# A change to a kernel

A Trainium2 kernel in raw Bass. Each change is traced through the code before it is run; then its result is given, and at the end why.

## The inputs

From the reference program:

~~~python
kernel_name = 'mk_cond_seq_d2_seqx_r4_63f1ce'
~~~

The reference program's inputs, by name, type and shape:

~~~text
x: float32 [64, 64, 256]
cond_256: float32 [64, 64]
L0_cond_attn_gamma_w: float32 [256, 64]
L0_cond_attn_beta_w: float32 [256, 64]
L0_cond_W_q: float32 [256, 256]
L0_cond_W_k: float32 [256, 256]
L0_cond_W_v: float32 [256, 256]
L0_cond_W_o: float32 [256, 256]
L0_cond_attn_alpha_w: float32 [256, 64]
L0_cond_ffn_gamma_w: float32 [256, 64]
L0_cond_ffn_beta_w: float32 [256, 64]
L0_cond_gate_w: float32 [1024, 256]
L0_cond_hidden_w: float32 [1024, 256]
L0_cond_out_w: float32 [256, 1024]
L0_cond_out_b: float32 [256]
L0_cond_ffn_alpha_w: float32 [256, 64]
L1_cond_weight: float32 [256]
L1_cond_bias: float32 [256]
L1_cond_lin_w: float32 [256, 64]
L1_cond_lin_b: float32 [256]
~~~

## The kernel

This version passes the check below. Parts that the changes do not touch are left out, as marked.

~~~python
from contextlib import ExitStack
import numpy as np
import concourse.bass as bass
from concourse import mybir
F32, F32R, BF16, I32 = mybir.dt.float32, mybir.dt.float32r, mybir.dt.bfloat16, mybir.dt.int32
ALU, ACT, AX = mybir.AluOpType, mybir.ActivationFunctionType, mybir.AxisListType
P = 128
B, L, D = 64, 64, 256
HEADS, DH = 16, 16
DT = 64
HID = 4 * D
KD = D // P
SEQ = 8
TOK = SEQ * L
GROUPS = B // SEQ
TT = TOK // P
G = 2
J = 4
CH = HID // P
SCALE = (HEADS / D) ** 0.5
EPS_RMS, EPS_LN = 1e-6, 1e-5
NEWTON = 3
# ... lines 23 to 29 stand in the diff
ZEROED = 1
HALF = TOK // 2
FIRST_DEN, FIRST_O, FIRST_PROJ = (7, 4), (6, 5), 0
FIRST_ORDER = tuple((h, part) for part in range(2) for h in range(2))
CUT_ON_DVE = (5,)
# ... lines 35 to 43 left out
C_END = C_SEL + G * SEQ * 2
# ... lines 45 to 56 left out
def build(nc, x, xT, condT, tabT, linT, linb, lnw, lnb, wqkT, wvT, woT, ghT, outT, outb_dram,
          consts, out):
    with ExitStack() as ctx:
        def sb(name, shape, dt=F32):
            return ctx.enter_context(nc.sbuf_tensor(name, shape, dt))
        def sem(name):
            return ctx.enter_context(nc.semaphore(name))
        cst = sb("cst", [P, C_END])
        sel = sb("sel", [P, G * SEQ, P], BF16)
        identb = sb("identb", [P, 64], BF16)
        wqk = sb("wqk", [P, 2, KD, 2 * D], F32R)
# ... lines 68 to 85 left out
        pt = sb("pt", [P, SEQ, J, L])
        x2n = sb("x2n", [P, TT, D])
        work_c = sb("work_c", [P, 2, TOK])
        x2g = sb("x2g", [P, KD, TOK])
        os_ = sb("os", [P, 2, G, TOK], F32R)
        x2 = sb("x2", [P, TT, D])
# ... lines 92 to 97 left out
        row_af = sb("row_af", [P, TT, D])
# ... lines 99 to 106 left out
        banks = ctx.enter_context(nc.psum_tensor("banks", [P, 8, 512], F32))
        rows_dram = nc.dram_tensor("rows_dram", [B, 4, D], F32, kind="Internal").ap()
        rs_dram = nc.dram_tensor("rs_dram", [GROUPS, TOK], F32, kind="Internal").ap()
        ident = cst[:, C_ID:C_ID + P]
        setup_area = pt[0:DT].rearrange("p b j q -> p (b j q)")
# ... lines 112 to 118 left out
        v_kept, v_swapped = (a[:, :, :].rearrange("p k n -> p (k n)") for a in (xn, work_c))
        max_t = banks[:, 6, :].bitcast(BF16)[:, 0:L]
        ld_tables, ld_lin, ld_x, ld_xt, ld_rs, ld_res, ld_aa, ld_af, ld_b, ld_shift = map(
            sem, ("ld_tables", "ld_lin", "ld_x", "ld_xt", "ld_rs", "ld_res", "ld_aa", "ld_af", "ld_b", "ld_shift"))
        ld_stage = [sem("ld_stage%d" % n) for n in range(9)]
        out_stored, rows_stored, rs_stored = map(sem, ("out_stored", "rows_stored", "rs_stored"))
        zeroed, selectors_ready = sem("zeroed"), sem("selectors_ready")
        tables_mm, rows_mm, tables_ready, identb_ready, setup_dve, setup_act, setup_pool = map(
            sem, ("tables_mm", "rows_mm", "tables_ready", "identb_ready", "setup_dve", "setup_act", "setup_pool"))
        stage_hi, stage_lo = sem("stage_hi"), sem("stage_lo")
        k_mm, q_mm, v_mm, s_mm, mt_mm, st_mm, den_mm, o_mm, xt_mm, op_mm, x2t_mm, gate_mm, hidden_mm, out_mm = map(
            sem, ("k_mm", "q_mm", "v_mm", "s_mm", "mt_mm", "st_mm", "den_mm", "o_mm", "xt_mm", "op_mm", "x2t_mm",
                  "gate_mm", "hidden_mm", "out_mm"))
        x0_steps, x0_hi, x0_lo = map(sem, ("x0_steps", "x0_hi", "x0_lo"))
        qpair_ready, ld_linw = sem("qpair_ready"), sem("ld_linw")
        k_ready, q_ready, v_out, v_moved, v_ready, max_ready, negmax_ready, p_ready = map(
            sem, ("k_ready", "q_ready", "v_out", "v_moved", "v_ready", "max_ready", "negmax_ready", "p_ready"))
        nt1_set, x_stats, norm1_steps, xs_scaled, xn_gamma, xn_scaled, xn_beta, xs_hi, xs_lo = map(
            sem, ("nt1_set", "x_stats", "norm1_steps", "xs_scaled", "xn_gamma", "xn_scaled", "xn_beta", "xs_hi", "xs_lo"))
        o_steps, o_hi, o_lo, x2_steps, x2_stats, norm2_steps, x2n_scaled = map(
            sem, ("o_steps", "o_hi", "o_lo", "x2_steps", "x2_stats", "norm2_steps", "x2n_scaled"))
        x2_gamma, x2_beta, x2s_hi, x2s_lo = map(sem, ("x2_gamma", "x2_beta", "x2s_hi", "x2s_lo"))
        first_beta = sem("first_beta")
        tanh_ready, h_steps, h_hi, h_lo = map(sem, ("tanh_ready", "h_steps", "h_hi", "h_lo"))
        x2_kept, x3_steps, ln_stats, ln_mean, ln_scaled, final_steps = map(
# ... lines 144 to 150 stand in the diff
        W = KD * TOK
        stage = (flat(x2n), flat(x2g)[:, 0:W // 2], flat(x2g)[:, W // 2:W], flat(x2), flat(act_t), flat(x2c),
                 flat(row_af), flat(row_b), flat(x2c))
        def ktiles(a):
            return a.rearrange("(k p) n -> p k n", p=P)
        chunks = [(ktiles(w), parts[:, 0], parts[:, 1]) for w, parts in ((wqkT, wqk), (wvT, wv), (woT, wo))]
        EARLY = len(chunks)
        for k in range(KD):
            for h in range(2):
                cols = slice(HID * h, HID * h + HID)
                chunks.append((ktiles(ghT)[:, k, cols], gh[:, 0, k, cols], gh[:, 1, k, cols]))
        for h in range(2):
            cs = slice(CH // 2 * h, CH // 2 * h + CH // 2)
            chunks.append((ktiles(outT)[:, cs], wout[:, 0, cs], wout[:, 1, cs]))
        def stage_view(n):
            shape = chunks[n][1].shape
            return stage[n] if len(shape) == 2 else stage[n].rearrange("p (a n) -> p a n", a=shape[1])
        def later(g):
            return not isinstance(g, int) or g > 0
        def is_last(g):
            return isinstance(g, int) and g == GROUPS - 1
        def rowed(g):
            return not isinstance(g, int) or g > 1
        def half_slot(a, n):
            s = n % 4
            return a[:, s // 2, ..., HALF * (s % 2):HALF * (s % 2) + HALF]
        def half_base(n):
# ... lines 178 to 183 stand in the diff
            return (4, 6, 4, 2)[n] if later(g) else 2 - 2 * (n // 2)
        def quarter(part):
            return slice(HALF * part, HALF * part + HALF)
        def bank_of_proj(g):
            return 6 if later(g) else FIRST_PROJ
        def bank_of_q(g):
            return 4 if later(g) else 0
        def bank_of_v(g):
            if not later(g):
                return 6
            return 2 if rowed(g) else 0
        def bank_of_k(g):
            return 4 if rowed(g) or not later(g) else 2
# ... lines 197 to 211 left out
        passes = [(k, a, b) for a, b in ((0, 0), (1, 0), (0, 1)) for k in range(KD)]
        RS = 1 + 3 * NEWTON
        XS, LS = TT + 1, 2 * TT + 1
        N2 = 1 + RS
        X2, X3, FS = 4, 2, 2
        block = ctx.enter_context(nc.Block())
        @block.sync
        def _(sp):
            def load_stage(n):
                if n == 8:
                    sp.wait_ge(stage_lo, 6)
                sp.dma_start(stage_view(n), chunks[n][0]).then_inc(ld_stage[n], 16)
# ... lines 224 to 239 left out
            def load_rs(g):
                sp.wait_ge(rs_stored, 16 * g - 16)
                sp.dma_start(rs_row[:, :], rs_in[g].to_broadcast([P, TOK])).then_inc(ld_rs, 16)
# ... lines 243 to 246 left out
            def load_rows(dst, r, g, done):
                for b in range(2):
                    sp.dma_start(dst[64 * b:64 * b + 64, :, :],
                                 rows_v[r][g][b:b + 1].to_broadcast([L, TT, D])).then_inc(done, 16)
            def load_aa(g):
                load_rows(row_aa, R_AA, g, ld_aa)
            def load_af(f):
                if later(f):
                    sp.wait_ge(x3_steps, X3 * f)
# ... lines 256 to 260 left out
            def load_shift(f):
                if later(f):
                    sp.wait_ge(final_steps, FS * f + (FS if is_last(f) else 0))
                load_rows(shift, R_SHIFT, f, ld_shift)
            def move_v(g):
                sp.wait_ge(v_out, 2 * g + 1)
                for e in range(2):
                    sp.dma_start(v_swapped[64 * e:64 * e + 64], v_kept[64 - 64 * e:128 - 64 * e])\
# ... lines 269 to 294 left out
            load_stage(8)
            move_v(1)
            def step(i, first=False):
                load_x(i + 1)
                load_res(i)
                load_aa(i)
                if first:
                    sp.wait_ge(stage_lo, 7)
                load_af(i - 1)
                if first:
                    sp.wait_ge(stage_lo, 8)
                    load_b(0)
                load_xt(i + 1)
                if first:
                    sp.wait_ge(setup_pool, SETUP_SHIFT)
# ... lines 310 to 342 left out
        def _(pe):
            mm = nc.tensor.matmul
            def warm_up(operand, n, bank=1):
                for _ in range(n):
                    mm(banks[:, bank, :], operand[:, 0:P], operand, start=True, stop=True)
            def setup_tables(names):
                pe.wait_ge(ld_tables, LD_TABLE)
                for i, t in enumerate(names):
# ... lines 351 to 361 left out
            def transpose_x(g):
                pe.wait_ge(xs_scaled, 2 * g + 1)
                if later(g):
                    pe.wait_ge(k_ready, 4)
                steps = [(t, k) for t in range(TT) for k in range(KD)]
                for n, (t, k) in enumerate(steps):
                    if not later(g) and n == len(steps) // 2:
                        pe.wait_ge(xs_scaled, 2)
# ... lines 370 to 379 stand in the diff
                            pe.wait_ge(stage_lo, 1)
                        if b and m == ms[0]:
# ... lines 382 to 388 stand in the diff
                    pe.wait_ge(xs_hi, g + 1)
                else:
                    pe.wait_ge(stage_hi, 1)
                    pe.wait_ge(x0_hi, 1)
                project_qk(g, 1, 4, k_mm)
            def q_proj(g):
                if rowed(g):
                    pe.wait_ge(k_ready, 4 * g + 4)
                elif not later(g):
                    pe.wait_ge(tables_ready, 3)
                project_qk(g, 0, bank_of_q(g), q_mm)
            def v_proj(g):
                base = bank_of_v(g)
                if not later(g):
                    pe.wait_ge(stage_hi, 2)
                    pe.wait_ge(stage_lo, 2)
                elif not isinstance(g, int) or g > 1:
                    pe.wait_ge(h_steps, 2 * CH * (g - 1))
# ... lines 407 to 414 stand in the diff
                        last = mm(banks[:, base + t // 2, D * (t % 2):D * (t % 2) + D],
# ... lines 416 to 422 stand in the diff
                    if n == 0:
                        pe.wait_ge(q_ready, 2)
                    if n == 1:
                        pe.wait_ge(q_ready, 4)
# ... lines 427 to 436 left out
                if n == 0:
                    pe.wait_ge(k_ready, 4 * g + 2)
                h, base = n // 2, bank_of_s(g, n)
                for i in range(4):
                    b = 4 * (n % 2) + i
                    for half in range(2):
                        r = slice(64 * half, 64 * half + 64)
                        last = mm(banks[:, base + half, 2 * L * i:2 * L * i + 2 * L], qpar[r, h, b],
                                  kpair[r, h, :, L * b:L * b + L], start=True, stop=True)
                last.then_inc(s_mm, 1)
            def transpose_max(g):
                if not later(g):
                    pe.wait_ge(v_out, 1)
                for half in range(2):
                    for e in range(2):
                        r = slice(64 * e, 64 * e + 64)
                        rows = slice(64 * half + 32 * e, 64 * half + 32 * e + 32)
                        last = nc.tensor.transpose(max_t[rows, :], smax[r, half], identb[r, :])
                last.then_inc(mt_mm, 1)
            def score_region(base, i, half):
                return banks[:, base + half, 2 * L * i:2 * L * i + 2 * L]
            def add_max(g, n, start):
                h, base = n // 2, bank_of_st(g, n)
# ... lines 460 to 475 left out
            def wait_for_scores(g):
                pe.wait_ge(negmax_ready, g + 1)
                pe.wait_ge(qpair_ready, 4 * g + 4)
                pe.wait_ge(k_ready, 4 * g + 4)
            def first_scores(m):
                h, part = FIRST_ORDER[m]
                n = 2 * h + part
                if m == 0:
                    pe.wait_ge(selectors_ready, 1)
                    wait_for_scores(0)
                elif m >= 2:
                    pe.wait_ge(p_ready, m - 1)
                products(0, n, True)
                add_max(0, n, False).then_inc(st_mm, 1)
            def scores(g, h):
                if h == 0:
                    wait_for_scores(g)
                else:
                    fed = 3 if is_last(g) else 5
                    pe.wait_ge(p_ready, 4 * g + 1)
                    pe.wait_ge(h_steps, 2 * CH * (g - 1) + 2 * fed)
# ... lines 497 to 500 left out
            def attend(g, h):
# ... lines 502 to 507 left out
                for j in range(J):
                    last = mm(banks[32 * j:32 * j + 32, den_bank, :], cst[:, C_BLK:C_BLK + 32], pt[:, :, j, :],
                              start=True, stop=True)
                last.then_inc(den_mm, 1)
                for b in range(SEQ):
                    for j in range(J):
                        last = mm(banks[32 * j:32 * j + 32, o_bank, L * b:L * b + L], vblk[:, b, J * h + j],
                                  pt[:, b, j, :], start=True, stop=True)
                last.then_inc(o_mm, 1)
            def first_sums(m):
                h, part = FIRST_ORDER[m]
                pe.wait_ge(p_ready, m + 1)
                if part:
                    pe.wait_ge(recip_first, h + 1)
                elif h:
# ... lines 523 to 529 stand in the diff
                if m == 0:
                    pe.wait_ge(v_ready, 4)
                if part:
                    pe.wait_ge(o_steps, h + 1)
                for b in range(4):
# ... lines 535 to 541 stand in the diff
                    for n in ns:
                        k, a, b = passes[n]
                        last = mm(banks[:, bank_of_proj(g) + t // 2, D * (t % 2):D * (t % 2) + D],
                                  os_[:, b, k, P * t:P * t + P], wo[:, a, k, :],
                                  start=(n == 0 and t % 2 == 0), stop=(n == 5 and t % 2 == 1))
# ... lines 547 to 562 stand in the diff
                tile(1, range(4))
                pe.wait_ge(o_lo, 2 * g + 2)
                tile(0, range(4, 6))
                tile(1, range(4, 6)).then_inc(op_mm, 1)
                tile(2, range(6))
                tile(3, range(6)).then_inc(op_mm, 1)
            def transpose_x2(g):
                for t in range(TT):
                    pe.wait_ge(x2n_scaled, TT * g + t + 1)
                    for k in range(KD):
                        last = nc.tensor.transpose(banks[:, 6 + k, P * t:P * t + P],
                                                   x2n[:, t, P * k:P * k + P], ident)
                        if t == TT - 1:
                            last.then_inc(x2t_mm, 1)
            def gate_hidden(f, c, alternate=False):
                base, back = (2 + 2 * (c % 2), 2) if alternate else (2, 1)
                if c == 0:
                    if not later(f):
                        pe.wait_ge(stage_lo, EARLY + 4)
                    if not alternate:
                        pe.wait_ge(v_out, 2 * f + 2)
# ... lines 584 to 589 stand in the diff
                for part, n in steps:
                    k, a, b = passes[n]
                    if c >= back and part and n == 0:
                        pe.wait_ge(h_steps, 2 * CH * f + 2 * (c - back) + 2)
                    if c == 0 and part == 0 and n == 1:
# ... lines 595 to 602 left out
            def ffn_out(f, c):
                if c == 0 and later(f):
                    pe.wait_ge(x3_steps, X3 * f)
                if c == 0 and not is_last(f):
                    pe.wait_ge(v_out, 2 * (f + 1) + 1)
                if not later(f) and c % (CH // 2) == 0:
                    pe.wait_ge(stage_lo, EARLY + 5 + c // (CH // 2))
                pe.wait_ge(h_hi, CH * f + c + 1)
                for a, b in ((0, 0), (1, 0), (0, 1)):
                    if b:
                        pe.wait_ge(h_lo, CH * f + c + 1)
                    for t in range(TT):
                        last = mm(banks[:, t // 2, D * (t % 2):D * (t % 2) + D], hs[:, c % 2, b, P * t:P * t + P],
                                  wout[:, a, c, :], start=(c == 0 and a == b and t % 2 == 0),
                                  stop=(c == CH - 1 and b == 1 and t % 2 == 1))
                last.then_inc(out_mm, 1)
            def gate_hidden_half(g, blocks):
# ... lines 620 to 623 left out
                for n, part, i in steps:
                    base, half, c = half_base(n), n // CH, n % CH
                    if i == 0 and n >= LAG:
                        pe.wait_ge(h_steps, 2 * CH * g + 2 * (n - LAG) + part + 1)
                    elif i == 0 and n > 0 and part == 0:
                        pe.wait_ge(h_steps, 2 * CH * g - 2 * (2 - n))
                    k, a, b = passes[i]
# ... lines 631 to 633 left out
                    last = mm(banks[:, base + part, 0:HALF], gh[:, a, k, w:w + P],
                              x2s[:, b, k, HALF * half:HALF * half + HALF], start=(i == 0), stop=(i == 5))
                    if i == 5:
                        last.then_inc((gate_mm, hidden_mm)[part], 1)
            def ffn_out_half(g, n):
                half, c = n // CH, n % CH
                h = half_slot(hs, n)
                if n == 0:
                    pe.wait_ge(x3_steps, X3 * g)
                pe.wait_ge(h_hi, CH * g + n + 1)
                for a, b in ((0, 0), (1, 0), (0, 1)):
                    if b:
                        pe.wait_ge(h_lo, CH * g + n + 1)
                    for t in range(2):
                        last = mm(banks[:, half, D * t:D * t + D], h[:, b, P * t:P * t + P], wout[:, a, c, :],
                                  start=(c == 0 and a == b and t == 0), stop=(c == CH - 1 and b == 1 and t == 1))
                last.then_inc(out_mm, 1)
            def head(g):
                if rowed(g):
                    k_proj(g)
# ... lines 654 to 666 stand in the diff
                v_proj(0)
                scores_for_max(0, 0)
                scores_for_max(0, 1)
                scores_for_max(0, 2)
                pe.wait_ge(v_out, 1)
                warm_up(wqk[:, 0, 0], WARM_LAST_MAX, 7)
                scores_for_max(0, 3)
                transpose_x(1)
                warm_up(wqk[:, 0, 0], WARM_MAX, 7)
                pe.wait_ge(max_ready, 4)
                pe.wait_ge(identb_ready, 2)
                transpose_max(0)
# ... lines 679 to 692 stand in the diff
                f = g - 1
# ... lines 694 to 701 stand in the diff
                scores_for_max(g, 3)
                gate_hidden(f, 2)
                pe.wait_ge(max_ready, 4 * g + 4)
                ffn_out(f, 1)
# ... lines 706 to 722 left out
            def last(g):
# ... lines 724 to 727 left out
                v_rest(g)
# ... lines 729 to 777 left out
        def _(act):
            def cut_hi(n):
                act.wait_ge(ld_stage[n], 16)
                nc.scalar.activation(chunks[n][1], stage_view(n), ACT.Copy).then_inc(stage_hi, 1)
            def setup_identity():
                act.wait_ge(ld_tables, LD_TABLE)
                for e in range(2):
                    nc.scalar.activation(identb[64 * e:64 * e + 64, :], ident[64 * e:64 * e + 64, 64 * e:64 * e + 64],
                                         ACT.Copy).then_inc(identb_ready, 1)
            def x0_split():
                for k, done in ((0, x0_hi), (1, xs_hi)):
                    act.wait_ge(x0_steps, 2 * k + 2)
                    nc.scalar.activation(xs[:, 0, k], xn[:, k, :], ACT.Copy).then_inc(done, 1)
            def xs_split(g):
                act.wait_ge(xn_beta, g)
                nc.scalar.activation(xs[:, 0], xn[:, :, :], ACT.Copy).then_inc(xs_hi, 1)
# ... lines 794 to 796 left out
            def pair_k(g, js):
                act.wait_ge(k_mm, g + 1)
                for j in js:
                    nc.scalar.activation(kpair[:, :, j, :], banks[:, bank_of_k(g):bank_of_k(g) + 2, :], ACT.Copy,
                                         scale=cst[:, C_PAIR + j:C_PAIR + j + 1]).then_inc(k_ready, 1)
            def par_k(g):
                base = bank_of_k(g)
                for e in range(2):
                    nc.scalar.activation(kpar[:, :, :, e, :], by_seq(banks[:, base:base + 2, :]), ACT.Copy,
                                         scale=cst[:, C_PAR + e:C_PAR + e + 1]).then_inc(k_ready, 1)
            def pair_q(g):
                base = bank_of_q(g)
                act.wait_ge(q_mm, g + 1)
                for h in (1, 0):
                    if h == 0:
                        act.wait_ge(q_ready, 4 * g + 2)
# ... lines 813 to 822 stand in the diff
                base = -(V_EARLY // 2) if rest else bank_of_v(g)
                src = banks[:, base + tiles[0] // 2:base + tiles[-1] // 2 + 1, :].rearrange("p k n -> p (k n)")
                skip = D * (tiles[0] % 2)
                nc.scalar.activation(v_kept[:, D * tiles[0]:D * (tiles[-1] + 1)], src[:, skip:skip + D * len(tiles)],
                                     ACT.Copy).then_inc(v_out, 1)
            def place_v(g, src, same):
                by_tile = vblk[:, :, :, :, :].rearrange("p (t s) j e d -> p t s j e d", s=2)
                v = src.rearrange("p (t j e d) -> p t j e d", t=TT, e=2, d=DH)
                for e in range(2):
                    r = slice(64 * e, 64 * e + 64)
                    nc.scalar.activation(by_tile[r, :, e if same else 1 - e, :, e, :], v[r, :, :, e, :], ACT.Copy)\
                        .then_inc(v_ready, 1)
            def place_v_kept(g):
                act.wait_ge(v_out, 2 * g + 1)
                place_v(g, v_kept, True)
# ... lines 838 to 840 left out
            def tanh(f, c, base=2):
                act.wait_ge(gate_mm, CH * f + c + 1)
                if c >= 2 or later(f):
                    act.wait_ge(h_lo, CH * f + c - 1)
                nc.scalar.activation(act_t[:, c % 2, :], banks[:, base, :], ACT.Tanh, scale=0.5)\
                    .then_inc(tanh_ready, 1)
            def hidden_hi(f, c):
                act.wait_ge(h_steps, 2 * CH * f + 2 * c + 2)
                if c >= 2 or later(f):
                    act.wait_ge(out_mm, CH * f + c - 1)
                nc.scalar.activation(hs[:, c % 2, 0, :], act_t[:, c % 2, :], ACT.Copy).then_inc(h_hi, 1)
            def first_exp(m):
# ... lines 853 to 866 stand in the diff
                act.wait_ge(o_steps, 4 * g + 2 * h + 2)
                nc.scalar.activation(os_[:, 0, h, :], work_c[:, 1, :], ACT.Copy).then_inc(o_hi, 1)
            def first_o_split(m):
                h, part = FIRST_ORDER[m]
                act.wait_ge(o_steps, m + 1)
                nc.scalar.activation(os_[:, 0, h, quarter(part)], work_c[:, 1, quarter(h)], ACT.Copy)\
                    .then_inc(o_hi if part else o_hi_first, 1)
            def x2_split(g):
                for k in range(KD):
                    if later(g):
# ... lines 877 to 879 left out
                    nc.scalar.activation(x2s[:, 0, k], x2g[:, k, :], ACT.Copy).then_inc(x2s_hi, 1)
# ... lines 881 to 886 left out
            def feed_half(g, n):
                a = half_slot(act_t, n)
                free = CH * g + n - 3 if n >= 4 else CH * g - 1 + n // 2
                act.wait_ge(gate_mm, CH * g + n + 1)
                act.wait_ge(h_lo, free)
                nc.scalar.activation(a, banks[:, half_base(n), 0:HALF], ACT.Tanh, scale=0.5).then_inc(tanh_ready, 1)
                act.wait_ge(h_steps, 2 * CH * g + 2 * n + 2)
                act.wait_ge(out_mm, free)
                nc.scalar.activation(half_slot(hs, n)[:, 0, :], a, ACT.Copy).then_inc(h_hi, 1)
            def feed(f, c, base=2):
                tanh(f, c, base)
# ... lines 898 to 907 stand in the diff
                cut_hi(0)
                cut_hi(1)
                setup_identity()
                x0_split()
                nc.scalar.activation(sel[:, :, :].rearrange("p c (e k) -> p (c e) k", e=2),
                                     cst[:, C_SEL:C_SEL + 2 * G * SEQ].unsqueeze(2).to_broadcast([P, 2 * G * SEQ, L]),
                                     ACT.Copy).then_inc(selectors_ready, 1)
# ... lines 915 to 920 left out
                keep_v(0)
                par_k(0)
                act.wait_ge(zeroed, ZEROED)
                place_v_kept(0)
                cut_hi(4)
# ... lines 926 to 943 stand in the diff
                if not later(f):
                    cut_hi(8)
                feed(f, 2)
                place_v_swapped(g)
# ... lines 948 to 964 left out
            def last(g):
                f = g - 1
                feed(f, 0)
                keep_v(g, rest=True)
# ... lines 969 to 989 left out
                act.wait_ge(hidden_mm, CH * g)
# ... lines 991 to 1007 left out
        def _(dve):
# ... lines 1009 to 1041 left out
            def square_sum(x, scratch, total, done):
                V.tensor_tensor_reduce(out=scratch, in0=x, in1=x, scale=1.0, scalar=0.0, op0=ALU.mult, op1=ALU.add,
                                       accum_out=total).then_inc(done, 1)
# ... lines 1045 to 1076 left out
            def x0_split():
                for k, hi, n, lo in ((0, x0_hi, 1, x0_lo), (1, xs_hi, 1, xs_lo)):
                    dve.wait_ge(hi, n)
                    V.tensor_tensor(xs[:, 1, k], xn[:, k, :], xs[:, 0, k].bitcast(F32), ALU.subtract).then_inc(lo, 1)
            def q_out(g):
                base = bank_of_q(g)
                dve.wait_ge(q_mm, g + 1)
# ... lines 1084 to 1100 left out
            def normalise(g, h):
# ... lines 1102 to 1110 left out
                if h:
                    dve.wait_ge(o_hi, 2 * g + 1)
                    dve.wait_ge(o_lo, 2 * g + 1)
# ... lines 1114 to 1124 left out
            def first_product(m):
                h, part = FIRST_ORDER[m]
                dve.wait_ge(recip_first, m + 1)
                if part:
                    dve.wait_ge(o_mm, h + 1)
                    dve.wait_ge(o_hi_first, h + 1)
                    dve.wait_ge(o_lo_first, h + 1)
                else:
                    dve.wait_ge(o_first, h + 1)
                V.tensor_tensor(work_c[:, 1, quarter(h)], banks[:, FIRST_O[h], quarter(part)],
                                work_c[:, 0, quarter(h)], ALU.mult).then_inc(o_steps, 1)
            def cut_hi(n):
                dve.wait_ge(ld_stage[n], 16)
                V.tensor_copy(chunks[n][1], stage_view(n)).then_inc(stage_hi_dve, 1)
# ... lines 1139 to 1145 left out
            def residual1_half(g, half):
                tiles = slice(2 * half, 2 * half + 2)
                dve.wait_ge(op_mm, 2 * g + half + 1)
                o = banks[:, bank_of_proj(g) + half, :].rearrange("p (t n) -> p t n", t=2)
                V.tensor_tensor(o, o, row_aa[:, tiles, :], ALU.mult).then_inc(x2_steps, 1)
                dve.wait_ge(x2_steps, X2 * g + 2 * half + 1)
                V.tensor_tensor(x2[:, tiles, :], o, xres[:, tiles, :], ALU.add).then_inc(x2_steps, 1)
# ... lines 1153 to 1157 left out
            def norm2(g):
                v, y, t = (nt2[:, i, :] for i in range(3))
                dve.wait_ge(x2_stats, TT * g + TT)
# ... lines 1161 to 1163 left out
                for t in range(TT):
                    V.tensor_scalar(x2n[:, t, :], x2[:, t, :], nt2[:, 1, t:t + 1], None, ALU.mult)\
                        .then_inc(x2n_scaled, 1)
# ... lines 1167 to 1175 left out
            def feed(f, c, base=2):
                a = act_t[:, c % 2, :]
                dve.wait_ge(tanh_ready, CH * f + c + 1)
                V.scalar_tensor_tensor(out=a, in0=a, scalar=1.0, in1=banks[:, base, :], op0=ALU.add,
                                       op1=ALU.mult).then_inc(h_steps, 1)
                dve.wait_ge(h_steps, 2 * CH * f + 2 * c + 1)
                dve.wait_ge(hidden_mm, CH * f + c + 1)
# ... lines 1183 to 1186 left out
            def residual2(f):
# ... lines 1188 to 1190 left out
                dve.wait_ge(out_mm, CH * f + CH)
                y = x3_banks()
                V.tensor_tensor(y, y, row_af[:, :, :], ALU.mult).then_inc(x3_steps, 1)
                dve.wait_ge(x3_steps, X3 * f + 1)
                dve.wait_ge(x2_kept, f + 1)
                V.tensor_tensor(final[:, :, :], y, x2c[:, :, :], ALU.add).then_inc(x3_steps, 1)
            def feed_half(g, n):
                a = half_slot(act_t, n)
                base = half_base(n)
                dve.wait_ge(tanh_ready, CH * g + n + 1)
                V.scalar_tensor_tensor(out=a, in0=a, scalar=1.0, in1=banks[:, base, 0:HALF], op0=ALU.add,
                                       op1=ALU.mult).then_inc(h_steps, 1)
                dve.wait_ge(h_steps, 2 * CH * g + 2 * n + 1)
                dve.wait_ge(hidden_mm, CH * g + n + 1)
                V.scalar_tensor_tensor(out=a, in0=a, scalar=0.5, in1=banks[:, base + 1, 0:HALF], op0=ALU.mult,
                                       op1=ALU.mult).then_inc(h_steps, 1)
            def alpha_half(g, h):
                dve.wait_ge(ld_af, 32 * g + 32)
                dve.wait_ge(out_mm, CH * g + CH * h + CH)
                y = x3_half(h)
                V.tensor_tensor(y, y, row_af[:, 2 * h:2 * h + 2, :], ALU.mult).then_inc(x3_steps, 1)
            def add_half(g, h):
                dve.wait_ge(x3_steps, X3 * g + 2 * h + 1)
                dve.wait_ge(x2_kept, g + h + 1)
                y = x3_half(h)
                V.tensor_tensor(y, y, x2c[:, 2 * h:2 * h + 2, :], ALU.add).then_inc(x3_steps, 1)
            def sums_half(g, h):
                dve.wait_ge(x3_steps, X3 * g + 2 * h + 2)
                for t in range(2):
                    V.bn_stats(stat[:, 2 * h + t, :], x3_half(h)[:, t, :]).then_inc(ln_stats, 1)
            def stats_half(g, h):
                tiles = slice(2 * h, 2 * h + 2)
                done = LS * g + 5 * h
                dve.wait_ge(ln_stats, done + 2)
# ... lines 1225 to 1227 left out
                dve.wait_ge(ln_stats, done + 4)
# ... lines 1229 to 1239 left out
            def finish_half(g):
                x3 = x3_half(1)
                for t in range(2):
                    V.scalar_tensor_tensor(out=x3[:, t, :], in0=x3[:, t, :], scalar=mv[:, 2 + t, 0:1],
                                           in1=w2[:, :], op0=ALU.subtract, op1=ALU.mult).then_inc(last_dve, 1)
# ... lines 1245 to 1255 left out
            def first():
                setup_rows()
                setup_weights()
                dve.wait_ge(stage_lo, 1)
# ... lines 1260 to 1286 left out
            def main(g, ln=True):
# ... lines 1288 to 1298 left out
                if ln:
                    dve.wait_ge(x3_steps, X3 * g - X3)
# ... lines 1301 to 1317 left out
            def layer_norm(f, n):
                dve.wait_ge(x3_steps, X3 * (f + 1))
# ... lines 1320 to 1324 left out
            def last(g):
# ... lines 1326 to 1348 left out
                for n in range(1, BLOCKS):
                    feed_half(g, n)
                    if n == 3:
                        dve.wait_ge(x3_steps, X3 * g)
# ... lines 1353 to 1407 left out
        def _(pool):
            tt = nc.gpsimd.tensor_tensor
            def gamma_xn(g):
                pool.wait_ge(ld_xt, 16 * g - 16)
                tt(by_seq(xn[:, :, :]), by_seq(xn[:, :, :]), table(GA, g), ALU.mult).then_inc(xn_gamma, 1)
# ... lines 1413 to 1417 left out
            def shift_xn(g):
                pool.wait_ge(xn_scaled, g - 1)
                tt(by_seq(xn[:, :, :]), by_seq(xn[:, :, :]), table(BA, g), ALU.add).then_inc(xn_beta, 1)
            def xs_split(g):
                pool.wait_ge(xs_hi, g + 1)
                tt(xs[:, 1], xn[:, :, :], xs[:, 0].bitcast(F32), ALU.subtract).then_inc(xs_lo, 1)
            def o_split(g, h):
                pool.wait_ge(o_hi, 2 * g + h + 1)
                tt(os_[:, 1, h, :], work_c[:, 1, :], os_[:, 0, h, :].bitcast(F32), ALU.subtract).then_inc(o_lo, 1)
            def first_o_split(m):
                h, part = FIRST_ORDER[m]
                pool.wait_ge(o_hi if part else o_hi_first, h + 1)
                cols = quarter(part)
                tt(os_[:, 1, h, cols], work_c[:, 1, quarter(h)], os_[:, 0, h, cols].bitcast(F32), ALU.subtract)\
                    .then_inc(o_lo if part else o_lo_first, 1)
            def beta_x2(g):
                for k in range(KD if later(g) else 1):
                    pool.wait_ge(x2_gamma, KD * g + k + 1)
                    tt(by_token(x2g[:, k, :]), by_token(x2g[:, k, :]), table(BF, g, k), ALU.add).then_inc(x2_beta, 1)
            def x2_split(g):
                for k in range(KD):
                    pool.wait_ge(x2s_hi, KD * g + k + 1)
                    tt(x2s[:, 1, k], x2g[:, k, :], x2s[:, 0, k].bitcast(F32), ALU.subtract).then_inc(x2s_lo, 1)
            def keep_x2(f):
                if later(f):
                    pool.wait_ge(x3_steps, X3 * f)
                else:
                    pool.wait_ge(stage_lo, len(chunks))
                pool.wait_ge(ld_b, 32 * f + 32)
                pool.wait_ge(x2_steps, X2 * f + X2)
                tt(x2c[:, :, :], x2[:, :, :], row_b[:, :, :], ALU.add).then_inc(x2_kept, 1)
            def finish_shift():
                pool.wait_ge(setup_act, 1)
                tt(cvec, cvec, lnb_b[0:B], ALU.add).then_inc(setup_pool, 1)
                pool.wait_ge(setup_pool, 1)
                tt(cvec, cvec, lnw_b[0:B], ALU.mult).then_inc(setup_pool, 1)
                pool.wait_ge(setup_pool, 2)
                tt(cvec, cvec, lnb_b[0:B], ALU.add).then_inc(setup_pool, 1)
            def weight_x3(f):
                pool.wait_ge(ln_scaled, TT * f + TT)
                tt(final[:, :, :], final[:, :, :], w2[:, :].unsqueeze(1).to_broadcast([P, TT, D]), ALU.mult)\
                    .then_inc(final_steps, 1)
            def shift_x3(f):
                pool.wait_ge(final_steps, FS * f + 1)
                pool.wait_ge(ld_shift, 32 * f + 32)
                tt(final[:, :, :], final[:, :, :], shift[:, :, :], ALU.add).then_inc(final_steps, 1)
            def hidden_lo(f, c):
                pool.wait_ge(h_hi, CH * f + c + 1)
                tt(hs[:, c % 2, 1, :], act_t[:, c % 2, :], hs[:, c % 2, 0, :].bitcast(F32), ALU.subtract)\
                    .then_inc(h_lo, 1)
            w2_half = w2[:, :].unsqueeze(1).to_broadcast([P, 2, D])
            def hidden_lo_half(g, n):
                pool.wait_ge(h_hi, CH * g + n + 1)
                h = half_slot(hs, n)
                tt(h[:, 1, :], half_slot(act_t, n), h[:, 0, :].bitcast(F32), ALU.subtract).then_inc(h_lo, 1)
            def keep_half(g, h):
                tiles = slice(2 * h, 2 * h + 2)
                pool.wait_ge(x3_steps, X3 * g)
                pool.wait_ge(ld_b, 32 * g + 32)
                pool.wait_ge(x2_steps, X2 * g + X2)
                tt(x2c[:, tiles, :], x2[:, tiles, :], row_b[:, tiles, :], ALU.add).then_inc(x2_kept, 1)
            def weight_half(f, h):
                tiles = slice(2 * h, 2 * h + 2)
                pool.wait_ge(ln_scaled, TT * f + 2 * h + 2)
                tt(final[:, tiles, :], final[:, tiles, :], w2_half, ALU.mult).then_inc(final_steps, 1)
            def shift_half(f, h):
                tiles = slice(2 * h, 2 * h + 2)
                pool.wait_ge(final_steps, FS * f + 2 * h + 1)
                pool.wait_ge(ld_shift, 32 * f + 32)
                tt(final[:, tiles, :], final[:, tiles, :], shift[:, tiles, :], ALU.add).then_inc(final_steps, 1)
            def cut_lo(n):
                if n in CUT_ON_DVE:
                    pool.wait_ge(stage_hi_dve, n - CUT_ON_DVE[0] + 1)
# ... lines 1491 to 1496 stand in the diff
                pool.wait_ge(xs_lo, 1)
                cut_lo(1)
                pool.wait_ge(norm1_steps, RS * 2)
                tt(xtok[:, :, :], xtok[:, :, :], nt1[:, 1, 0, :].unsqueeze(2).to_broadcast([P, TT, D]),
                   ALU.mult).then_inc(xs_scaled, 1)
                cut_lo(2)
                cut_lo(3)
                finish_shift()
# ... lines 1505 to 1516 stand in the diff
                    cut_lo(8)
                hidden_lo(f, 1)
                if later(f):
                    keep_x2(f)
                hidden_lo(f, 2)
                hidden_lo(f, 3)
                if not later(f):
# ... lines 1524 to 1536 left out
                pool.wait_ge(x2n_scaled, TT * (g + 1))
# ... lines 1538 to 1541 left out
            def last(g):
# ... lines 1543 to 1567 left out
                tt(final[:, 0:2, :], final[:, 0:2, :], w2_half, ALU.mult).then_inc(last_pool, 1)
                pool.wait_ge(last_pool, 1)
                pool.wait_ge(ld_shift, 32 * g + 32)
                tt(final[:, 0:2, :], final[:, 0:2, :], shift[:, 0:2, :], ALU.add).then_inc(last_pool, 1)
# ... lines 1572 to 1610 left out
~~~

## The check

Each version is built for the chip and then run in the instruction-level simulator with its race detector on. The run must end, and the outputs must be finite and agree with the reference within bounds. A version can fail by a data race, a semaphore race, a deadlock, NaN or inf, wrong values, a read of memory that it has not written, or a refusal by the build. The simulator fills memory that was never written with NaN and refuses most reads of bytes that still belong to an earlier tile.

## Change 1, to the kernel above

~~~diff
--- before.py
+++ after.py
@@ -23,7 +23,7 @@
 LD_TABLE = 16 * 3
 LD_SHIFT = 16 * 4
 SETUP_TANH, SETUP_ALPHAS, SETUP_SHIFT = 1, 4, 3
-WARM_LOADS, WARM_LAST_MAX, WARM_MAX, WARM_NORM = 3, 2, 2, 4
+WARM_LOADS, WARM_LAST_MAX, WARM_MAX, WARM_NORM = 3, 2, 2, 3
 BLOCKS = 2 * CH
 LAG = 3
 V_EARLY = 3
@@ -144,7 +144,7 @@
             sem, ("x2_kept", "x3_steps", "ln_stats", "ln_mean", "ln_scaled", "final_steps"))
         den_first, o_first, recip_first, o_hi_first, o_lo_first = map(
             sem, ("den_first", "o_first", "recip_first", "o_hi_first", "o_lo_first"))
-        stage_hi_dve = sem("stage_hi_dve")
+        stage_hi_dve, stage_lo_rest = sem("stage_hi_dve"), sem("stage_lo_rest")
         last_dve, last_pool = sem("last_dve"), sem("last_pool")
         def flat(a):
             return a[:, :, :].rearrange("p a n -> p (a n)")
@@ -178,6 +178,10 @@
             return (6, 2, 4)[n % 3]
         def x3_half(h):
             return banks[:, h, :].rearrange("p (t n) -> p t n", t=2)
+        p_more = [flat(a).rearrange("p (b j q) -> p b j q", b=4, j=J) for a in (x2, x2g)]
+        def p_first(m):
+            h, part = FIRST_ORDER[m]
+            return p_more[h] if part else pt[:, 4 * h:4 * h + 4]
         def bank_of_s(g, n):
             return 6 - 2 * (n % 2) if later(g) else 2 - 2 * (n % 2)
         def bank_of_st(g, n):
@@ -370,10 +374,11 @@
                     last = nc.tensor.transpose(banks[:, 4 + k, P * t:P * t + P],
                                                xtok[:, t, P * k:P * k + P], ident)
                 last.then_inc(xt_mm, 1)
-            def project_qk(g, which, base, done, ms=range(G)):
+            def project_qk(g, which, base, done, ms=range(G), ns=range(6)):
                 for m in ms:
                     c = D * which + P * m
-                    for n, (k, a, b) in enumerate(passes):
+                    for n in ns:
+                        k, a, b = passes[n]
                         if not later(g) and which and m == 0 and n == 1:
                             pe.wait_ge(xs_hi, 1)
                         if not later(g) and which and m == 0 and n == 2:
@@ -382,7 +387,7 @@
                             pe.wait_ge(xs_lo, g + 1)
                         last = mm(banks[:, base + m, :], wqk[:, a, k, c:c + P], xs[:, b, k, :],
                                   start=(n == 0), stop=(n == 5))
-                if ms[-1] == G - 1:
+                if ms[-1] == G - 1 and ns[-1] == 5:
                     last.then_inc(done, 1)
             def k_proj(g):
                 if later(g):
@@ -407,8 +412,6 @@
                 else:
                     pe.wait_ge(x2_steps, X2)
                 project_v(base, range(V_EARLY if later(g) else TT))
-                if not rowed(g) and later(g):
-                    project_v(base, range(V_EARLY, TT))
             def project_v(base, tiles):
                 for t in tiles:
                     for n, (k, a, b) in enumerate(passes):
@@ -416,7 +419,10 @@
                                   xs[:, a, k, P * t:P * t + P], wv[:, b, k, :], start=(n == 0), stop=(n == 5))
                 last.then_inc(v_mm, 1)
             def v_rest(g):
-                pe.wait_ge(x3_steps, X3 * (g - 1))
+                if rowed(g):
+                    pe.wait_ge(x3_steps, X3 * (g - 1))
+                else:
+                    pe.wait_ge(v_out, 2)
                 project_v(-(V_EARLY // 2), range(V_EARLY, TT))
             def scores_for_max(g, n):
                 if not later(g):
@@ -523,7 +529,7 @@
                     pe.wait_ge(xn_beta, 1)
                 for j in range(J):
                     last = mm(banks[32 * j:32 * j + 32, FIRST_DEN[h], quarter(part)], cst[:, C_BLK:C_BLK + 32],
-                              pt[:, 4 * h:4 * h + 4, j, :], start=True, stop=True)
+                              p_first(m)[:, :, j, :], start=True, stop=True)
                 last.then_inc(den_mm if part else den_first, 1)
             def first_values(m):
                 h, part = FIRST_ORDER[m]
@@ -535,7 +541,7 @@
                     n = 4 * part + b
                     for j in range(J):
                         last = mm(banks[32 * j:32 * j + 32, FIRST_O[h], L * n:L * n + L], vblk[:, n, J * h + j],
-                                  pt[:, 4 * h + b, j, :], start=True, stop=True)
+                                  p_first(m)[:, b, j, :], start=True, stop=True)
                 last.then_inc(o_mm if part else o_first, 1)
             def o_proj(g):
                 def tile(t, ns):
@@ -547,16 +553,21 @@
                     return last
                 if not later(g):
                     pe.wait_ge(stage_lo, 3)
-                    for half, hi, lo in ((0, o_hi_first, o_lo_first), (1, o_hi, o_lo)):
-                        pe.wait_ge(hi, 2)
-                        tile(2 * half, range(4))
-                        tile(2 * half + 1, range(4))
-                        if not half:
-                            pe.wait_ge(xs_hi, 2)
-                            project_qk(1, 1, bank_of_k(1), k_mm, (0,))
-                        pe.wait_ge(lo, 2)
-                        tile(2 * half, range(4, 6))
-                        tile(2 * half + 1, range(4, 6)).then_inc(op_mm, 1)
+                    pe.wait_ge(o_hi_first, 2)
+                    tile(0, range(4))
+                    tile(1, range(4))
+                    pe.wait_ge(xs_hi, 2)
+                    project_qk(1, 1, bank_of_k(1), k_mm, (0,), range(4))
+                    pe.wait_ge(o_lo_first, 2)
+                    tile(0, range(4, 6))
+                    tile(1, range(4, 6)).then_inc(op_mm, 1)
+                    project_qk(1, 1, bank_of_k(1), k_mm, (0,), range(4, 6))
+                    pe.wait_ge(o_hi, 2)
+                    tile(2, range(4))
+                    tile(3, range(4))
+                    pe.wait_ge(o_lo, 2)
+                    tile(2, range(4, 6))
+                    tile(3, range(4, 6)).then_inc(op_mm, 1)
                     return
                 pe.wait_ge(o_hi, 2 * g + 2)
                 tile(0, range(4))
@@ -584,6 +595,8 @@
                     pe.wait_ge(x2s_hi, KD * f + 1)
                 elif c >= back:
                     pe.wait_ge(h_steps, 2 * CH * f + 2 * (c - back) + 1)
+                if c == CH // 2 and not later(f):
+                    pe.wait_ge(stage_lo_rest, 1)
                 steps = [(part, n) for part in range(2) for n in range(6)]
                 if c == 0:
                     steps.sort(key=lambda step: step[1] >= 4)
@@ -654,13 +667,16 @@
                 else:
                     project_qk(g, 1, bank_of_k(g), k_mm, (1,))
                 v_proj(g)
-                if not rowed(g):
-                    pe.wait_ge(x2_stats, TT)
-                    warm_up(wqk[:, 0, 0], WARM_NORM, 7)
-                transpose_x2(g - 1)
                 if rowed(g):
+                    transpose_x2(g - 1)
                     ffn_out(g - 2, CH - 1)
-                q_proj(g)
+                    q_proj(g)
+                else:
+                    project_qk(g, 0, bank_of_q(g), q_mm, (0,))
+                    transpose_x2(g - 1)
+                    project_qk(g, 0, bank_of_q(g), q_mm, (1,))
+                    pe.wait_ge(k_ready, 4 * g + 4)
+                    warm_up(wqk[:, 0, 0], WARM_NORM, bank_of_k(g))
             def first():
                 k_proj(0)
                 q_proj(0)
@@ -679,14 +695,14 @@
                 first_scores(0)
                 first_scores(1)
                 first_sums(0)
+                first_scores(2)
+                first_sums(1)
+                first_scores(3)
                 first_values(0)
-                first_sums(1)
-                first_scores(2)
                 first_values(1)
-                first_scores(3)
                 first_sums(2)
+                first_sums(3)
                 first_values(2)
-                first_sums(3)
                 first_values(3)
                 o_proj(0)
             def main(g):
@@ -694,8 +710,7 @@
                 gate_hidden(f, 0)
                 scores_for_max(g, 0)
                 scores_for_max(g, 1)
-                if rowed(g):
-                    v_rest(g)
+                v_rest(g)
                 gate_hidden(f, 1)
                 ffn_out(f, 0)
                 scores_for_max(g, 2)
@@ -813,10 +828,6 @@
                     for j in range(2):
                         nc.scalar.activation(qpair[:, h, j, :], banks[:, base + h, :], ACT.Copy,
                                              scale=cst[:, C_PAIR + j:C_PAIR + j + 1]).then_inc(qpair_ready, 1)
-            def keep_v_second():
-                act.wait_ge(v_mm, 3)
-                nc.scalar.activation(v_kept[:, :], banks[:, bank_of_v(1):bank_of_v(1) + 2, :]
-                                     .rearrange("p k n -> p (k n)"), ACT.Copy).then_inc(v_out, 2)
             def keep_v(g, rest=False):
                 act.wait_ge(v_mm, 2 * g + 1 if rest or not later(g) else 2 * g)
                 tiles = range(V_EARLY, TT) if rest else range(V_EARLY if later(g) else TT)
@@ -853,14 +864,15 @@
                 h, part = FIRST_ORDER[m]
                 act.wait_ge(st_mm, m + 1)
                 if part:
-                    act.wait_ge(o_first, h + 1)
-                exp_of(bank_of_st(0, 2 * h + part), 4 * h)
+                    act.wait_ge(stage_lo, EARLY + 1 - h)
+                exp_of(bank_of_st(0, 2 * h + part), p_first(m))
             def exp(g, n):
                 act.wait_ge(st_mm, 4 * g + n + 1)
                 act.wait_ge(o_mm, 2 * g + n // 2)
-                exp_of(bank_of_st(g, n), 4 * (n % 2))
-            def exp_of(base, b):
-                nc.scalar.activation(pt[:, b:b + 4].rearrange("p b (a j) q -> p a b (j q)", a=2),
+                b = 4 * (n % 2)
+                exp_of(bank_of_st(g, n), pt[:, b:b + 4])
+            def exp_of(base, p):
+                nc.scalar.activation(p.rearrange("p b (a j) q -> p a b (j q)", a=2),
                                      banks[:, base:base + 2, :].rearrange("p a (b n) -> p a b n", b=4), ACT.Exp,
                                      scale=SCALE).then_inc(p_ready, 1)
             def o_split(g, h):
@@ -898,10 +910,7 @@
                 hidden_hi(f, c)
             def head(g):
                 k_out(g)
-                if rowed(g):
-                    keep_v(g)
-                else:
-                    keep_v_second()
+                keep_v(g)
                 x2_split(g - 1)
                 pair_q(g)
             def first():
@@ -926,18 +935,19 @@
                 place_v_swapped(0)
                 first_exp(0)
                 first_exp(1)
+                first_exp(2)
                 xs_split(1)
-                first_exp(2)
+                first_exp(3)
+                first_o_split(0)
+                first_o_split(1)
                 cut_hi(6)
-                first_exp(3)
-                for m in range(4):
-                    first_o_split(m)
+                first_o_split(2)
+                first_o_split(3)
                 cut_hi(7)
             def main(g, ln=True):
                 f = g - 1
                 feed(f, 0)
-                if rowed(g):
-                    keep_v(g, rest=True)
+                keep_v(g, rest=True)
                 tanh(f, 1)
                 place_v_kept(g)
                 hidden_hi(f, 1)
@@ -1491,6 +1501,10 @@
                 else:
                     pool.wait_ge(stage_hi, n + 1 - (len(CUT_ON_DVE) if n > CUT_ON_DVE[0] else 0))
                 tt(chunks[n][2], stage_view(n), chunks[n][1].bitcast(F32), ALU.subtract).then_inc(stage_lo, 1)
+            def cut_lo_half(n, half):
+                pool.wait_ge(stage_hi, n)
+                cols = slice(TOK * half, TOK * half + TOK)
+                return tt(chunks[n][2][:, cols], stage_view(n)[:, cols], chunks[n][1][:, cols].bitcast(F32), ALU.subtract)
             def first():
                 nc.gpsimd.memset(vblk[:, :, :, :, :], 0.0).then_inc(zeroed, 1)
                 cut_lo(0)
@@ -1505,12 +1519,14 @@
                 cut_lo(4)
                 cut_lo(5)
                 xs_split(1)
-                cut_lo(6)
                 for m in range(4):
                     first_o_split(m)
+                pool.wait_ge(x2n_scaled, TT)
+                cut_lo_half(6, 0).then_inc(stage_lo, 1)
             def main(g, ln=True):
                 f = g - 1
                 if not later(f):
+                    cut_lo_half(6, 1).then_inc(stage_lo_rest, 1)
                     cut_lo(7)
                 hidden_lo(f, 0)
                 if not later(f):
~~~

### Trace

1. Hunks in order.
- WARM_NORM becomes 3, and semaphore `stage_lo_rest` is new.
- `p_first` places part 1 of group 0's probabilities in x2 (h=0) or x2g (h=1).
- `project_qk` gains `ns`.
- `v_proj(1)` does three tiles, and `v_rest(1)` does tile 3 after `v_out` 2.
- Sums, values and exp use `p_first`.
- `o_proj(0)` is unrolled around a split k projection.
- `gate_hidden` waits `stage_lo_rest` at c=4.
- `head(1)` splits q around `transpose_x2(0)` and warms the k bank.
- PE and ACT orders of the first group change, and `keep_v_second` goes.
- `cut_lo(6)` becomes two Pool halves, the second inside `main(1)`.

2. Do the new probability buffers fit? flat(x2) has TT*D = 1024 columns and flat(x2g) has KD*TOK = 1024. The view b=4, j=4, q=64 is also 1024. All are fp32, like pt, so the matmul and ACT operands stay legal.

3. Are x2 and x2g free at the exp? Stage 3 is x2; stages 1 and 2 are the halves of x2g. `first_exp(2)` (h=0) waits `stage_lo` 4, so `cut_lo(0..3)` are done. `first_exp(3)` (h=1) waits 3, so `cut_lo(1)` and `cut_lo(2)` are done. `cut_lo(3)` waits `stage_hi` 4. The printed ACT calls are cuts 0, 1, then 4 after a gap; cuts 2 and 3 are not printed, but `cut_lo(4)` needs count 5, which is consistent with them coming earlier. The next writer of x2, `residual1_half`, waits `op_mm` 1, which follows `first_values(3)` on in-order PE. These buffers are safe.

4. PE order against banks. Scores use banks 2-3, 0-1, 2-3, 0-1 for m=0..3. m=2 waits `p_ready` 1 and m=3 waits 2, so each earlier exp has read its banks. Denominators use banks 7 and 4. `first_sums(2)` waits `recip_first` 1 and `first_sums(3)` waits 2. Values use banks 6 and 5; m=2 waits `o_steps` 1 and m=3 waits 2. `first_sums(1)` waits `xn_beta` 1 before touching bank 4.

5. Can this order lock? `first_values(0)` and `(1)` precede `first_sums(2)`, so DVE can do reciprocal 0, product 0, reciprocal 1, product 1 in either interleaving. `first_sums(3)` needs only `recip_first` 2. Product 2 waits `o_hi_first` 1 and `o_lo_first` 1; ACT splits m=0 and 1 after exp 3, which waits only `st_mm` 4 and `stage_lo` 3. Pool reaches its splits after `xs_split(1)`, which ACT has fed. No cycle appears in the printed lines.

6. `o_proj(0)`: tiles use banks 0-1, already read since `p_ready` 4 was met, and k uses bank 2. n=0..3 then 4..5 accumulate in bank 2 with no other `start` there. With ms=(0,) no `k_mm` is raised; the head's (1,) call with the full range raises it. The xs_lo wait still falls at n=4.

7. V for group 1. `project_v(0, range(3))` raises `v_mm` to 2, and `keep_v(1)` waits 2 and reads columns 0..767 of banks 0-1. `v_out` becomes 2. `v_rest(1)` waits 2, and base -1 + 3//2 = 0 puts tile 3 in bank 0, columns 256..511. `keep_v(1, rest=True)` waits `v_mm` 3, and its src is bank 0 with skip 256. `v_out` becomes 3, which `move_v(1)` and `ffn_out(0,0)` wait for. The counts hold.

8. Head. q of m=0 goes to bank 4 and m=1 to bank 5, while the transposes go to banks 6-7. The warm-up on bank 2 waits `k_ready` 8, after ACT has read k. `gate_hidden(0,0)` waits `v_out` 2, later in ACT order than k's copies. This closes.

9. `cut_lo_half` counts. ACT cuts 0, 1, 2, 3, 4 and 6 make `stage_hi` 6, matching `wait_ge(stage_hi, n)` with n=6. `stage_lo` is 6 after cut 5, 7 after half 0, 8 after cut 7 and 9 after cut 8, so the `len(chunks)` wait for 9 holds. Chunk 6 covers the last 1024 columns of k=1, and half 1 is its columns 512..1023. The matmuls of c>=4 are guarded by `stage_lo_rest`, as far as the omitted column arithmetic shows.

10. Who overwrites the staging buffer of chunk 6? stage[6] is `flat(row_af)`. `step(1, first=True)` on SP does `sp.wait_ge(stage_lo, 7)` and then `load_af(0)`, which DMAs all of row_af. Formerly 7 meant that `cut_lo(6)` had read the whole buffer. Now 7 is raised by `cut_lo_half(6, 0)`, which reads columns 0..511 only. `cut_lo_half(6, 1)` reads row_af columns 512..1023 later and raises only `stage_lo_rest`. The sole printed waiter on that semaphore is PE at c=4.

11. Does another chain order half 1 before the DMA? SP passes `move_v(1)` at `v_out` 3. That needs ACT `feed(0,0)` and PE `v_rest(1)`. `gate_hidden(0,0)` waits `stage_lo` 7 (EARLY+4), which half 0 supplies. x2s_lo for group 0 could come from Pool, but that split is not in the printed body of `main(1)` before half 1, whose first instruction is half 1 itself. DVE's feed waits `tanh_ready` and `hidden_mm`; ACT's `hidden_hi(0,0)` waits `h_steps`. None consumes a Pool signal raised after half 1.

12. `load_x(2)` and `load_res(1)` have omitted waits. `load_aa(1)` has none. The data they protect are xtok and xres, whose readers shown are PE, Pool's earlier scaling and DVE. The wait for `stage_lo` 8, which would cover half 1 because cut 7 follows it on Pool, stands after `load_af`, before `load_b(0)`. It comes too late to protect row_af. Nothing printed orders the Pool read with the DMA write.

13. Weighing. The buffers, banks and counts of steps 2 to 9 hold. The row_af write against Pool's second-half read is unordered. In time the read probably finishes first, so values may be right, yet the detector should report the missing order. The forecast is a data race on row_af between `load_af(0)` and `cut_lo_half(6, 1)`; the remaining doubt lies in the omitted SP waits.

Verdict before the run: it fails with a data race (chance of passing: 13 in 100).

### Result

The version failed with a data race.

~~~text
RaceCondition: Single-core race (core 0)
WRITE(row_af) without proper synchronization with prior op READ(row_af) which is Pool instruction #26, but this WRITE is only synchronized with Pool instructions through #25. The current op is SDMA packets on HWDGE queue of SP (qSPDynamicHW) engines 0,1,2,3,4,5,6,7,8,9,10,11,12,13,14,15 (#31 on engine 0).
Prior Instruction I-4211 :  PL TensorTensor wait:S[stage_hi]>=6 out=[dt.float32r@gh_set+7680:[[8192, 128], [1, 512]]] in=[dt.float32@row_af_set+512:[[1024, 128], [1, 512]], dt.float32@gh_set+3584:[[8192, 128], [1, 512]]] op=AluOpType.subtract  update:S[stage_lo_rest]++1
Current Instruction I-93 :  SP DMACopy wait:S[stage_lo]>=7 out=[dt.float32@row_af_set:[[1024, 64], [256, 4], [1, 256]]] in=[dt.float32@rows_dram_set+256:[[0, 64], [2048, 4], [1, 256]]] queue=qSPDynamicHW mode=Copy oob_is_err=True cce_op=AluOpType.bypass single_packet=False ant_dge_precooked=False  update:S[ld_af]+=16
~~~

## Trying a fix

Step 10 found this fault: Pool #26 is `cut_lo_half(6, 1)`, reading `row_af` from column 512, while I-93, `load_af(0)`, waits only `stage_lo` 7, and by the message it is synchronized with Pool only through #25. SP needs `stage_lo_rest` 1 before that load; waiting there preserves the split.

~~~diff
--- before.py
+++ after.py
@@ -305,4 +305,5 @@
                 if first:
                     sp.wait_ge(stage_lo, 7)
+                    sp.wait_ge(stage_lo_rest, 1)
                 load_af(i - 1)
                 if first:
~~~

The new wait puts the DMA into `row_af` after both half reads. A lock is unlikely: the next printed SP wait, `stage_lo` 8, already needs `cut_lo(7)`, which follows half 1 on Pool, and `residual2(0)` needs the row only after the gate blocks. The other staging counts still match their loads. The remaining risk is a second race hidden behind this one, in bank or buffer reuse on left-out lines. Chance of passing: 88 in 100.

The patched version passed the check.

The pass confirms that `load_af(0)` now follows both half reads and that the added wait makes no lock; the patched version was not run on a chip. The patch cures the fault and keeps the halves, giving up only the chance to fill `row_af` before the second half is read. The kept wait for `stage_lo` 7 is satisfied by then. No other printed load relies on `stage_lo` 7.

## Why change 1 failed

A write on another engine or queue must be ordered after the completion of every earlier read of its bytes, by that read's own signal or by one ordered after it. The rule comes from the message and from the overview of the Trainium skill, "Trainium Architecture — The Big Picture", which calls unsynchronised concurrent access a real hazard. Before the change the seventh increment of `stage_lo` came from `cut_lo(6)`, which read all 1024 columns.

A chip has the same gap: if the DMA landed first, the low part of `gh` would be computed from alpha rows. That is a possible harm, not run.

The trace in hindsight. The forecast was right, and by the real cause. Step 10 decided it, by setting the count that SP awaits against the columns that the first half reads. Step 11 then looked for another chain; the message settles that doubt, and the patched version passes once the missing wait is there.

One side statement is false. Step 5 says that `first_sums(3)` needs only `recip_first` 2, but it also waits `p_ready` 4. The conclusion of step 5 stands, because the fourth exp needs `st_mm` 4, which `first_scores(3)` raises earlier on PE, and `stage_lo` 3. Step 9's counts recount correctly: six ACT cuts for `stage_hi`, then `stage_lo` at 7, 8 and 9.

Step 3 inferred ACT cuts 2 and 3 from a count. Step 9's column split, step 11's place for Pool's x2 split and step 12's account of `load_x` and `load_res` rested on left-out lines. "In time the read probably finishes first" in step 13 is a guess that no run shows.

To carry over. When one instruction that signals a shared counter is split and only the first part keeps the signal, check each wait on that count, including a DMA that reuses the source buffer, and not only the readers of the result.
